# A change to a kernel

A Trainium2 kernel in Tile for eight cores. Each change is traced through the code before it is run; then its result is given, and at the end why.

## The inputs

From the reference program:

~~~python
kernel_name = 'mk_cond_seq_d2_seqx_r2_1871d7'
~~~

The reference program's inputs, by name, type and shape, before any split over the cores:

~~~text
x: bfloat16 [8, 512, 576]
cond_1152: bfloat16 [8, 576]
L0_cond_W_qkv: bfloat16 [576, 1728]
L0_cond_b_qkv: bfloat16 [1728]
L0_cond_W_proj: bfloat16 [576, 576]
L0_cond_b_proj: bfloat16 [576]
L0_cond_W_fc1: bfloat16 [576, 2304]
L0_cond_b_fc1: bfloat16 [2304]
L0_cond_W_fc2: bfloat16 [2304, 576]
L0_cond_b_fc2: bfloat16 [576]
L0_cond_W_ada: bfloat16 [576, 3456]
L0_cond_b_ada: bfloat16 [3456]
L1_cond_P: bfloat16 [576, 64]
L1_cond_W: bfloat16 [2016, 576]
L1_cond_b: bfloat16 [2016]
~~~

## The kernel

This version passes the check below. Parts that the changes do not touch are left out, as marked.

~~~python
import numpy as np
import concourse.bass as bass
from concourse import mybir
from concourse.libnrt import (
    PhysicalAddress,
    get_dma_mask_from_physical,
    logical_to_physical_core_id,
)
BF = mybir.dt.bfloat16
F32 = mybir.dt.float32
U32 = mybir.dt.uint32
ALU = mybir.AluOpType
ACT = mybir.ActivationFunctionType
L, C, H, D, FF, R = 512, 576, 16, 36, 2304, 64
NV = 2016
EPS = 1e-6
def input_shard_spec():
    return {
        "x": (("core_a", "core_b", "hbm"), None, None),
        "L1_cond_W": (("core_a", "core_b", "hbm"), None),
        "L1_cond_b": (("core_a", "core_b", "hbm"),),
    }
def _kw(j):
    return 128 if j < 4 else 64
def _kb(j):
    return 128 if j < 4 else 65
def kernel(tc, ins, outs):
    nc = tc.nc
    V, S, G, T = nc.vector, nc.scalar, nc.gpsimd, nc.tensor
# ... lines 30 to 40 left out
    TAGS = {"hT": "a", "x3T": "a", "Wqkv": "h", "W2": "h", "W1": "i", "gath2": "i", "qkd": "j", "gath0": "j",
            "WadaA": "k", "gath1": "k", "xh": "l", "xh2": "l", "x2pT": "l", "WLT": "lt", "mrow": "lt", "zr": "lt", "x3": "b", "oT": "b", "ob": "o2", "va": "o2"}
    ET = mybir.EngineType
    with (
# ... lines 45 to 50 left out
        tc.tile_pool(name="dr", bufs=1, space=bass.MemoryType.DRAM) as dp,
    ):
        def wt(shape, dt, name):
            return wp.tile(shape, dt, name=name, tag=TAGS.get(name, name))
        def halves(ap):
            return ap.rearrange("p (n c) -> p n c", n=2)
# ... lines 57 to 65 left out
        off_s = wt([64, 1], U32, "off_s")
        WadaA = wt([128, 5, 2 * C], BF, "WadaA")
        WadaS = wt([128, 5, 288], BF, "WadaS")
        Wqkv = wt([128, 5, 3 * C], BF, "Wqkv")
        Wpr = wt([128, 5, C], BF, "Wpr")
        b2b = wt([128, C], BF, "b2b")
        P = wt([128, 5, R], BF, "P")
        WL = wt([126, 2, C], BF, "WL")
        WLT = wt([128, 5, 252], BF, "WLT")
        def load_w(t, w, b, c0, c1, o, eng):
            n = c1 - c0
            eng.dma_start(out=t[:, 0:4, o:o + n], in_=w[0:512, c0:c1].rearrange("(k p) c -> p k c", p=128))
            eng.dma_start(out=t[0:64, 4, o:o + n], in_=w[512:576, c0:c1])
            eng.dma_start(out=t[64:65, 4, o:o + n], in_=b[c0:c1].rearrange("(o c) -> o c", o=1))
# ... lines 80 to 87 left out
        for k in range(0, 4, 2):
            nc.sync.dma_start(out=WadaA[:, k:k + 2, :], in_=wada[k * 128:(k + 2) * 128, 0:2 * C].rearrange("(k p) c -> p k c", p=128))
        nc.sync.dma_start(out=WadaA[0:64, 4, :], in_=wada[512:576, 0:2 * C])
        nc.sync.dma_start(out=WadaA[64:65, 4, :], in_=bada[0:2 * C].rearrange("(o c) -> o c", o=1))
        load_w(Wqkv, wqkv, bqkv, 0, C, 0, nc.sync)
        load_w(Wqkv, wqkv, bqkv, C, 2 * C, C, nc.sync)
# ... lines 94 to 112 left out
        def pad(name, n=1, bufs=2, dt=F32):
            if name not in pads:
                pads[name] = [0, []]
                for b in range(bufs):
                    t = wp.tile([128, n, 128], dt, name="%s_%d" % (name, b))
                    G.memset(t[:], 0.0)
                    pads[name][1].append(t)
            e = pads[name]
            e[0] += 1
            return e[1][e[0] % len(e[1])]
        for nm, n, bufs, dt in (("Gram", 1, 1, F32), ("Gramh", 1, 1, BF), ("Wh", 2, 2, BF), ("t1h", 1, 1, BF), ("cth", 1, 1, BF)):
            pad(nm, n, bufs, dt)
        PT = wt([128, 640], F32, "PT")
# ... lines 126 to 130 left out
        pcol = pb.tile([128, 5, 8], F32, name="pcol", tag="qr")
        V.memset(pcol[:, 4, :], 0.0)
        def dummy(n):
            for _ in range(n):
                wrm = pmm.tile([128, 512], F32, name="wrm", tag="mm")
                T.matmul(wrm[:, 0:256], lhsT=ones_b[:], rhs=ones_b[:, None, :].broadcast_to([128, 2, 128]), start=True, stop=True)
        CP = 640
# ... lines 138 to 140 left out
        def ln_stats(src, t0, nt, sl):
            for t in range(t0, t0 + nt):
                for g in range(2):
                    V.bn_stats(st[:, sl + t, g, :], src[:, t, g * 288:(g + 1) * 288])
                V.bn_aggr(mv[:, sl + t, :], st[:, sl + t, :, :])
                V.tensor_scalar(rs[:, sl + t:sl + t + 1], mv[:, sl + t, 1:2], EPS, None, ALU.add)
        def ln_rs(t0, nt, sl):
            a, b = sl + t0, sl + t0 + nt
            G.tensor_tensor(rs[:, a:b], rs[:, a:b], mhalf[:, 0:nt], ALU.pow)
        sm = wt([128, 8, 3], F32, "sm")
        def ln_stats_act(src, t, nt, sl):
            jka = s2.tile([128, C], BF, name="jka", bufs=1)
            i = sl + t
            S.activation(jka[:], src[:, t, :], ACT.Copy, accum_out=sm[:, i, 0:1])
            S.activation(sm[:, i, 1:2], sm[:, i, 0:1], ACT.Copy, scale=-1.0 / C)
            S.activation(jka[:], src[:, t, :], ACT.Square, bias=sm[:, i, 1:2], accum_out=sm[:, i, 2:3])
            S.activation(rs[:, i:i + 1], sm[:, i, 2:3], ACT.Copy, scale=1.0 / C, bias=EPS)
            S.activation(mv[:, i, 0:1], sm[:, i, 0:1], ACT.Copy, scale=1.0 / C)
        def ln_norm(dst, src, t0, nt, sl):
            for t in range(t0, t0 + nt):
                V.tensor_scalar(dst[:, t, :], src[:, t, :], mv[:, sl + t, 0:1], rs[:, sl + t:sl + t + 1], ALU.subtract, ALU.mult)
        ada = wt([128, 6, 5], F32, "ada")
        def mod_T(dst, src, t0, nt, s_sc, s_sh, j, two=False):
            w = _kw(j)
            pt = pa.tile([128, L], BF, name="ptr", tag="ss") if two else pmm.tile([128, L], BF, name="ptr", tag="mm")
            for t in range(nt):
                T.transpose(pt[0:w, t * 128:(t + 1) * 128], src[:, t0 + t, j * 128:j * 128 + w], idb)
            d_ = dst[0:w, j, t0 * 128:(t0 + nt) * 128]
            def evac(on_act):
                if on_act:
                    S.activation(d_, pt[0:w, 0:nt * 128], ACT.Identity, scale=ada[0:w, s_sc, j:j + 1], bias=ada[0:w, s_sh, j:j + 1])
                else:
                    V.tensor_scalar(d_, pt[0:w, 0:nt * 128], ada[0:w, s_sc, j:j + 1], ada[0:w, s_sh, j:j + 1], ALU.mult, ALU.add)
            return evac
        idb = conb[:, 0:128]
        idf = con[:, 0:128]
        id64 = con[0:64, 0:64]
        mSU = con[0:64, 128:192]
        mN = con[0:64, 192:256]
        xh = wt([128, 4, C], BF, "xh")
        def q(t, i=0):
            return t[0:64, i, 0:64]
        def mmq(out, lt, li, rt, ri):
            T.matmul(out, lhsT=lt[:, li, :], rhs=rt[:, ri, 0:64], start=True, stop=True)
        def psq(name, n=1):
            return pb.tile([128, n, 64], F32, name=name, tag="qr")
        U = wt([128, 5, 128], BF, "U")
        UT = wt([64, C], BF, "UT")
        UTs = wt([128, C], BF, "UTs")
        Gf = wt([128, C], BF, "Gf")
        Ar = wt([64, 64], F32, "Ar")
        jk = wt([64, 64], F32, "jk")
        gok = wt([128, 2], F32, "gok")
        G.memset(gok[:], 0.0)
        def qr_steps(NH=3, NF=2, NSW=9, NSH=5, LS=4):
            pG = psq("pG")
            for j in range(5):
                T.matmul(pG[0:64, 0], lhsT=P[0:_kw(j), j, :], rhs=P[0:_kw(j), j, :], start=(j == 0), stop=(j == 4))
            Gm = pad("Gram")
            V.tensor_copy(q(Gm), pG[0:64, 0])
            Gh = pad("Gramh")
            V.tensor_copy(q(Gh), q(Gm))
            dg = wt([64, 1], F32, "dg")
            V.tensor_tensor_reduce(out=jk[:], in0=q(Gm), in1=id64, scale=1.0, scalar=0.0, op0=ALU.mult, op1=ALU.add, accum_out=dg[:])
            G.tensor_tensor(dg[:], dg[:], mhalf[0:64, 0:1], ALU.pow)
            yield
            pt = pb.tile([64, 640], BF, name="ppt", tag="qr")
            for j in range(5):
                w = _kw(j)
                T.transpose(pt[:, j * 128:j * 128 + w], P[0:w, j, :], idb[0:w, 0:w])
            S.activation(PT[0:64, 0:C], pt[:, 0:C], ACT.Copy)
            Wb = pad("Wh")
            V.tensor_scalar(q(Wb, 0), id64, dg[:], None, ALU.mult)
            V.tensor_scalar(q(Wb, 1), id64, dg[:], None, ALU.mult)
            yield
            for it in range(NH + NF):
                h = "h" if it < NH else ""
                p1 = psq("p1")
                mmq(p1[:, 0], Gh if h else Gm, 0, Wb, 1)
                t1 = pad("t1" + h)
                V.tensor_copy(q(t1), p1[0:64, 0])
                yield
                p2 = psq("p2")
                mmq(p2[:, 0], Wb, 1, t1, 0)
                ct = pad("ct" + h)
                V.tensor_tensor(q(ct), p2[0:64, 0], mN, ALU.mult)
                if it == NH + NF - 1:
                    jg = wt([64, 64], F32, "jg")
                    V.scalar_tensor_tensor(jg[:], id64, -0.5, q(ct), ALU.mult, ALU.add)
                    gn = wt([64, 4], F32, "gn")
                    V.tensor_tensor_reduce(out=jg[:], in0=jg[:], in1=jg[:], scale=1.0, scalar=0.0, op0=ALU.mult, op1=ALU.add, accum_out=gn[:, 0:1])
                yield
                pw = psq("pw", 2)
                mmq(pw[:, 1], Wb, 0, ct, 0)
                Wn = pad("Wh" if it < NH - 1 else "Wb")
                mmq(pw[:, 0], ct, 0, Wb, 0)
                V.scalar_tensor_tensor(Wn[0:64, :, 0:64], Wb[0:64, :, 0:64], 1.5, pw[0:64], ALU.mult, ALU.subtract)
                Wb = Wn
                yield
            Q1 = wt([64, 2, 64], F32, "Q1")
            pu = psq("pu", 6)
            T.matmul(pu[:, 5], lhsT=Wb[:, 1, :], rhs=PT[:, 0:64], start=True, stop=True)
            for j in range(5):
                T.matmul(pu[:, j], lhsT=PT[:, j * 128:(j + 1) * 128], rhs=Wb[:, 1, 0:64], start=True, stop=True)
            V.tensor_copy(Q1[:], pu[0:64, 0:6:5, :])
            V.tensor_copy(U[:, :, 0:64], pu[:, 0:5, :])
            yield
            put = pb.tile([128, 640], BF, name="put", tag="qr")
            for j in range(5):
                T.transpose(put[:, j * 128:(j + 1) * 128], U[:, j, :], idb)
            V.tensor_copy(UT[:], put[0:64, 0:C])
            VV = Q1
            d0 = wt([64, 1], F32, "d0")
            V.tensor_tensor_reduce(out=jk[:], in0=Q1[:, 0, :], in1=id64, scale=1.0, scalar=0.0, op0=ALU.mult, op1=ALU.add, accum_out=d0[:])
            d = d0
            for it in range(NSW + 1):
                sg = qp.tile([64, 1], F32, name="sg")
                V.tensor_scalar(sg[:], d[:], 0.0, 2.0, ALU.is_ge, ALU.mult)
                if it == NSW:
                    V.tensor_scalar(sg[:], sg[:], -1.0, None, ALU.add)
                    G.tensor_tensor(gn[:, 1:2], d[:], dprev[:], ALU.subtract)
                    G.tensor_tensor(gn[:, 1:2], gn[:, 1:2], gn[:, 1:2], ALU.mult)
                    G.tensor_tensor(gn[:, 2:3], d[:], d[:], ALU.mult)
                    break
                u = qp.tile([64, 1], F32, name="u")
                V.scalar_tensor_tensor(u[:], sg[:], -1.0, d[:], ALU.add, ALU.add)
                h = "h" if it < NSH else ""
                Us, LT = pad("Us" + h), pad("LT" + h)
                V.reciprocal(u[:], u[:])
                V.scalar_tensor_tensor(q(Us), VV[:, 0, :], u[:], mSU, ALU.mult, ALU.mult)
                V.tensor_tensor(q(LT), VV[:, 1, :], mSU, ALU.mult)
                yield 1.6
                pv2 = psq("pv2", 2)
                mmq(pv2[:, 0], LT, 0, Us, 0)
                mmq(pv2[:, 1], Us, 0, LT, 0)
                dprev = d
                d = qp.tile([64, 1], F32, name="d")
                V.tensor_tensor_reduce(out=jk[:], in0=pv2[0:64, 0], in1=id64, scale=-1.0, scalar=d0[:], op0=ALU.mult, op1=ALU.add, accum_out=d[:])
                VV = qp.tile([64, 2, 64], F32, name="VV")
                V.tensor_tensor(VV[:], Q1[:], pv2[0:64], ALU.subtract)
            V.tensor_scalar(UTs[0:64, :], UT[:], sg[:], None, ALU.mult)
            Au = pad("t1")
            B, N, Zs = pad("Gram"), pad("ct"), pad("Us")
            EF = pad("Wb")
            N2 = pad("Us")
            SC = 2.0 ** -LS
            V.scalar_tensor_tensor(q(Au), Ar[:], SC, mSU, ALU.mult, ALU.mult)
            yield 1.2
            pAT = pb.tile([128, 128], F32, name="pAT", tag="qr")
            T.transpose(pAT[:], Au[:, 0, :], idf)
            V.tensor_tensor(q(B), q(Au), pAT[0:64, 0:64], ALU.subtract)
            yield 1.2
            pN = psq("pN")
            mmq(pN[:, 0], B, 0, B, 0)
            V.tensor_copy(q(N), pN[0:64, 0])
            yield 1.2
            pN2 = psq("pN2")
            mmq(pN2[:, 0], N, 0, N, 0)
            V.tensor_copy(q(N2), pN2[0:64, 0])
            V.tensor_tensor_reduce(out=jg[:], in0=q(N2), in1=q(N2), scale=1.0, scalar=0.0, op0=ALU.mult, op1=ALU.add, accum_out=gn[:, 3:4])
            G.tensor_scalar(gn[:, 0:1], gn[:, 0:1], 1e-6, None, ALU.is_le)
            G.tensor_scalar(gn[:, 1:2], gn[:, 1:2], 2.5e-11, None, ALU.is_le)
            G.tensor_scalar(gn[:, 2:3], gn[:, 2:3], 4e-10, None, ALU.is_ge)
            G.tensor_scalar(gn[:, 3:4], gn[:, 3:4], 0.0015, None, ALU.is_le)
            G.tensor_tensor(gn[:, 0:2], gn[:, 0:2], gn[:, 2:4], ALU.mult)
            G.tensor_tensor(gok[0:64, 1:2], gn[:, 0:1], gn[:, 1:2], ALU.mult)
            yield 1.2
            pN3 = psq("pN3")
            mmq(pN3[:, 0], N, 0, N2, 0)
            N3 = wt([64, 64], F32, "N3")
            V.tensor_copy(N3[:], pN3[0:64, 0])
            ev = wt([64, 64], F32, "ev")
            V.tensor_scalar(ev[:], N3[:], -1.0 / 720, None, ALU.mult)
            V.scalar_tensor_tensor(ev[:], q(N2), 1.0 / 24, ev[:], ALU.mult, ALU.add)
            V.scalar_tensor_tensor(ev[:], q(N), -0.5, ev[:], ALU.mult, ALU.add)
            V.scalar_tensor_tensor(q(Zs), N3[:], -1.0 / 5040, id64, ALU.mult, ALU.add)
            V.scalar_tensor_tensor(q(Zs), q(N2), 1.0 / 120, q(Zs), ALU.mult, ALU.add)
            V.scalar_tensor_tensor(q(Zs), q(N), -1.0 / 6, q(Zs), ALU.mult, ALU.add)
            yield 2.4
            pod = psq("pod")
            mmq(pod[:, 0], B, 0, Zs, 0)
            V.tensor_tensor(q(EF, 0), ev[:], pod[0:64, 0], ALU.subtract)
            V.tensor_tensor(q(EF, 1), ev[:], pod[0:64, 0], ALU.add)
            yield 1.2
            for it in range(LS):
                pe = psq("pe", 2)
                mmq(pe[:, 0], EF, 1, EF, 0)
                mmq(pe[:, 1], EF, 0, EF, 1)
                E2 = pad("Wb")
                V.scalar_tensor_tensor(E2[0:64, :, 0:64], EF[0:64, :, 0:64], 2.0, pe[0:64], ALU.mult, ALU.add)
                EF = E2
                yield 1.2
            Fs = pad("Gramh")
            V.tensor_copy(q(Fs), q(EF, 1))
            for n in range(2):
                cs = slice(n * 288, (n + 1) * 288)
                pg = pb.tile([128, 512], F32, name="pg", tag="qr")
                T.matmul(pg[:, 0:288], lhsT=Fs[:, 0, :], rhs=UTs[:, cs], start=True, stop=True)
                V.tensor_scalar(Gf[0:64, cs], pg[0:64, 0:288], sg[:], None, ALU.mult)
                yield 1.2
        qr_it = qr_steps()
        due = [0.0, 1.0]
        def qr(n=1):
            for _ in range(n):
                due[:] = [0.0, next(qr_it, None) or 0.7]
        def tick(us):
            due[0] += us
            if due[0] >= due[1]:
                qr()
        dummy(11)
        scT = wt([128, 5], BF, "scT")
        V.memset(scT[:], 1.0)
        scF = wt([128, 5, 8], F32, "scF")
        sce = wt([128, 5, 8], F32, "sce")
        scP = wt([128, 5, 2, 8], BF, "scP")
        for j in range(5):
            T.matmul(pcol[0:_kw(j), j, :], lhsT=call[:, j * 128:j * 128 + _kw(j)], rhs=idb[0:8, 0:8], start=True, stop=True)
        S.activation(sce[:], pcol[:], ACT.Exp, scale=-1.0)
        ln_stats_act(xt, 3, 1, 0)
        ln_stats(xt, 0, 1, 0)
        V.tensor_copy(con[:], conb[:])
        V.tensor_scalar(sce[:], sce[:], 1.0, None, ALU.add)
        V.reciprocal(sce[:], sce[:])
        V.tensor_tensor(scF[:], pcol[:], sce[:], ALU.mult)
        S.activation(scT[:, 0:4], scF[:, 0:4, bass.ds(pid, 1)].rearrange("p k o -> p (k o)"), ACT.Copy)
        S.activation(scT[0:64, 4:5], scF[0:64, 4, bass.ds(pid, 1)], ACT.Copy)
        ln_stats(xt, 1, 1, 0)
        ln_rs(0, 2, 0)
        ln_stats(xt, 2, 1, 0)
        ln_rs(2, 2, 0)
        ln_norm(xh, xt, 0, 4, 0)
        dummy(8)
        qr()
        dummy(13)
        G.tensor_copy(scP[:, :, 0, :], scF[:])
        G.tensor_tensor(scP[:, :, 1, :], scF[:], scP[:, :, 0, :], ALU.subtract)
        G.memset(scP[64:65, 4, 0, :], 1.0)
        G.memset(scP[64:65, 4, 1, :], 0.0)
        ptrs = [pa.tile([128, 4, 512], BF, name="ptr4", tag="ss"), pa.tile([128, 4, 512], BF, name="ptr4", tag="ss")]
        def x_tr(t):
            for j in range(5):
                w = _kw(j)
                T.transpose(ptrs[j % 2][0:w, j // 2, t * 128:(t + 1) * 128], xh[:, t, j * 128:j * 128 + w], idb)
        pda = pmm.tile([128, 2, 5], F32, name="pada", tag="mm")
        def pada(k):
            for s_ in range(2):
                for j in range(5):
                    w = _kw(j)
                    T.matmul(pda[0:w, s_, j:j + 1], lhsT=WadaA[0:_kb(k), k, s_ * C + j * 128:s_ * C + j * 128 + w],
                             rhs=scT[0:_kb(k), k:k + 1], start=False, stop=False)
        T.matmul(pda[:].rearrange("p s j -> p (s j)"), lhsT=ones_b[:], rhs=zb[:], start=True, stop=False)
        pada(0)
        pada(1)
        x_tr(0)
        x_tr(1)
        pada(2)
        x_tr(2)
        dummy(3)
        x_tr(3)
        pada(3)
        pada(4)
        T.matmul(pda[:].rearrange("p s j -> p (s j)"), lhsT=ones_b[:], rhs=zb[:], start=False, stop=True)
        dummy(5)
        due[0] = -1.5
        V.tensor_copy(ada[:, 0, :], pda[:, 0, :])
        V.tensor_scalar(ada[:, 1, :], pda[:, 1, :], 1.0, None, ALU.add)
        for j in range(5):
            w = _kw(j)
            if j % 2:
                S.activation(hT[0:w, j, :], ptrs[1][0:w, j // 2, :], ACT.Identity, scale=ada[0:w, 1, j:j + 1], bias=ada[0:w, 0, j:j + 1])
            else:
                V.tensor_scalar(hT[0:w, j, :], ptrs[0][0:w, j // 2, :], ada[0:w, 1, j:j + 1], ada[0:w, 0, j:j + 1], ALU.mult, ALU.add)
        for nm, n, bufs in (("Wb", 2, 2), ("t1", 1, 1), ("ct", 1, 1)):
            pad(nm, n, bufs)
        qkd = wt([128, 9, L], BF, "qkd")
        qkp = [wt([128, 8, L], BF, "qp"), wt([128, 8, L], BF, "kp")]
        nd = 0
        def qk_chunk(m, on_act):
            pq = pmm.tile([128, L], F32, name="pq", tag="mm")
            for k in range(5):
                T.matmul(pq[:], lhsT=Wqkv[0:_kb(k), k, m * 128:(m + 1) * 128], rhs=hT[0:_kb(k), k, :], start=(k == 0), stop=(k == 4))
                tick(0.3)
            if on_act:
                S.activation(qkd[:, m, :], pq[:], ACT.Copy)
            else:
                V.tensor_copy(qkd[:, m, :], pq[:])
            for sec in range(2):
                for h in range(H):
                    r0 = sec * C + 36 * h
                    a, b = max(r0, m * 128), min(r0 + 36, (m + 1) * 128)
                    if a < b:
                        p = 64 * (h % 2) + a - r0
                        eng = nc.sync if nonlocal_nd[0] % 3 else nc.gpsimd
                        nonlocal_nd[0] += 1
                        eng.dma_start(out=qkp[sec][p:p + b - a, h // 2, :], in_=qkd[a - m * 128:b - m * 128, m, :])
        nonlocal_nd = [0]
        va = wt([128, 4, H, 37], BF, "va")
        o = wt([128, 4, CP], BF, "o")
        def v_tile(t, n):
            pv = pmm.tile([128, 512], F32, name="pv", tag="mm")
            for k in range(5):
                T.matmul(pv[:, 0:288], lhsT=hT[0:_kb(k), k, t * 128:(t + 1) * 128],
                         rhs=Wqkv[0:_kb(k), k, 2 * C + n * 288:2 * C + (n + 1) * 288], start=(k == 0), stop=(k == 4))
            tick(0.7)
            V.tensor_copy(va[:, t, 8 * n:8 * n + 8, 0:36], pv[:, 0:288].rearrange("p (h d) -> p h d", d=36))
        qT, kT = qkp
        HQ = 256
        pTs = {}
        rcs = wt([128, 16, 2, 2, 1], F32, "rcs")
        rflat = rcs[:].rearrange("p u t e o -> p (u t e o)")
        def scores(u, dm=0):
            hf, hp = divmod(u, 8)
            q0 = hf * HQ
            pT = s2.tile([128, 2, 2, 2, HQ], BF, name="pT", bufs=5)
            pTs[u] = pT
            for kk in range(2):
                ps = pa.tile([128, 2, 2, HQ], F32, name="ps", tag="ss")
                for i in range(2):
                    kt = 2 * kk + i
                    for e in range(2):
                        T.matmul(ps[:, e, i, :], lhsT=kT[64 * e:64 * e + 36, hp, kt * 128:(kt + 1) * 128],
                                 rhs=qT[64 * e:64 * e + 36, hp, q0:q0 + HQ], start=True, stop=True)
                S.activation(pT[:, kk], ps[:], ACT.Exp, scale=1.0 / 6.0)
                if kk == 0:
                    dummy(dm)
            tick(0.6)
        def values(u, tk=True):
            hf, hp = divmod(u, 8)
            pT = pTs.pop(u)
            po = pmm.tile([128, 2, 2, 37], F32, name="po", tag="mm")
            for qt in range(2):
                for e in range(2):
                    for kt in range(4):
                        T.matmul(po[:, qt, e, :], lhsT=pT[:, kt // 2, e, kt % 2, qt * 128:(qt + 1) * 128],
                                 rhs=va[:, kt, 2 * hp + e, :], start=(kt == 0), stop=(kt == 3))
            if tk:
                tick(0.4)
            rc = rcs[:, u]
            V.reciprocal(rc, po[:, :, :, 36:37])
            V.tensor_tensor(o[:, 2 * hf:2 * hf + 2, hp * 72:(hp + 1) * 72].rearrange("p t (e d) -> p t e d", e=2),
                            po[:, :, :, 0:36], rc.broadcast_to([128, 2, 2, 36]), ALU.mult)
        vmy = wt([8, 252], F32, "vmy")
        amy = wt([8, 288], BF, "amy")
        vd = dp.tile([64 + 8 * NV + 64, 1], F32, name="vd")
        ad = dp.tile([8, 8, 288], BF, name="ad")
        vbody = vd[64:64 + 8 * NV, :].rearrange("(b r f) o -> b r (f o)", b=8, r=8)
        zz = wt([1, 64], F32, "zz")
        ga = wt([128, C], BF, "ga")
        gm = wt([128, C], BF, "gm")
        mrow_ = []
        def slice_w():
            for j0, j1 in ((0, 3), (3, 5)):
                pwl = pmm.tile([128, 3, 252], BF, name="pwl", tag="mm")
                for j in range(j0, j1):
                    for t in range(2):
                        T.transpose(pwl[0:_kw(j), j - j0, t * 126:(t + 1) * 126], WL[:, t, j * 128:j * 128 + _kw(j)], idb[0:126, 0:126])
                if j0 == 0:
                    V.tensor_copy(WLT[:, 0:3, :], pwl[:])
                else:
                    V.tensor_copy(WLT[:, 3, :], pwl[:, 0, :])
                    V.tensor_copy(WLT[0:64, 4, :], pwl[0:64, 1, :])
        def slice_a():
            pas = pmm.tile([8, 288], F32, name="pas", tag="mm")
            for k in range(5):
                T.matmul(pas[:], lhsT=scP[0:_kb(k), k, 0, :], rhs=WadaS[0:_kb(k), k, :], start=(k == 0), stop=(k == 4))
            V.tensor_copy(amy[:], pas[:])
        def slice_v():
            pvl = pmm.tile([128, 2, 16], F32, name="pvl", tag="mm")
            for t in range(2):
                for k in range(5):
                    T.matmul(pvl[0:126, t, :], lhsT=WLT[0:_kb(k), k, t * 126:(t + 1) * 126], rhs=scP[0:_kb(k), k, :, :], start=(k == 0), stop=(k == 4))
            vlo = wt([126, 2, 8], F32, "vlo")
            V.tensor_copy(vlo[:], pvl[0:126, :, 8:16])
            vsum = wt([126, 2, 8], F32, "vsum")
            V.tensor_tensor(vsum[:], pvl[0:126, :, 0:8], vlo[:], ALU.add)
            return vsum
        def slice_v2(vsum):
            pvt = pmm.tile([8, 256], F32, name="pvt", tag="mm")
            for t in range(2):
                T.transpose(pvt[:, t * 128:t * 128 + 126], vsum[:, t, :], idf[0:126, 0:126])
            V.tensor_copy(vmy[:].rearrange("p (t f) -> p t f", t=2), pvt[:].rearrange("p (t f) -> p t f", t=2)[:, :, 0:126])
            G.memset(zz[:], 0.0)
            nc.sync.dma_start(out=vd[0:64, :].rearrange("n o -> o n"), in_=zz[:])
            nc.sync.dma_start(out=vd[64 + 8 * NV:, :].rearrange("n o -> o n"), in_=zz[:])
            S.activation(off_s[:], off_a[:, bass.ds(pid, 1)], ACT.Copy)
            cvc = tc.collective(replica_groups=[list(range(8))], shared_outs=[vbody, ad[:]], sems=2)
            cv = cvc.__enter__()
            na = cv.remote_dma_broadcast_einops(ad[:], amy[:], remote_sem=cv.sems[1], repeat="R p f -> S p R f")
            nv = cv.remote_dma_broadcast_einops(vbody, vmy[:], remote_sem=cv.sems[0], repeat="R p f -> S p R f")
            def done():
                cv.wait_inc(cv.sems[1], na, acquire=[ad[:]])
                cv.wait_inc(cv.sems[0], nv, acquire=[vbody])
                cvc.__exit__(None, None, None)
            cv_done.append(done)
        cv_done = []
        def rows_in():
            cv_done[0]()
            mrow = wt([15, 128], BF, "mrow")
            G.memset(mrow[:], 0.0)
            mrow_.append(mrow)
            adr = ad[bass.ds(pid_sp, 1), :, :].rearrange("b r f -> b (r f)")
            amr = adr[:, C:4 * C].rearrange("o (s c) -> o s c", s=3)
            for s_ in range(3):
                nc.sync.dma_start(out=mrow[4 * s_:4 * s_ + 4, :], in_=amr[0, s_, 0:512].rearrange("(j p) -> j p", p=128))
            nc.sync.dma_start(out=mrow[12:15, 0:64], in_=amr[0, :, 512:576])
            nc.sync.dma_start(out=ga[:], in_=adr[:, 0:C].broadcast_to([128, C]))
            nc.sync.dma_start(out=gm[:], in_=adr[:, 3 * C:4 * C].broadcast_to([128, C]))
            nc.sync.dma_start(out=b2b[:], in_=ins["L0_cond_b_fc2"].rearrange("(o c) -> o c", o=1).broadcast_to([128, C]))
            G.indirect_dma_start(out=Ar[:], out_offset=None, in_=vd[:, :],
                                 in_offset=bass.IndirectOffsetOnAxis(ap=off_s[:, 0:1], axis=0))
        def scale_wpr(k):
            G.tensor_tensor(Wpr[0:_kb(k), k, :], Wpr[0:_kb(k), k, :], ga[0:_kb(k), :], ALU.mult)
        def mlp_cols():
            mrow = mrow_[0]
            pmc = pmm.tile([128, 15], BF, name="pmc", tag="mm")
            T.transpose(pmc[:], mrow[:], idb[0:15, 0:15])
            V.tensor_copy(ada[:, 3:6, 0:4], pmc[:, 0:12].rearrange("p (s j) -> p s j", s=3))
            V.tensor_copy(ada[:, 3:6, 4], pmc[:, 12:15])
            G.tensor_scalar(ada[:, 4, :], ada[:, 4, :], 1.0, None, ALU.add)
        qk_chunk(0, True)
        G.memset(U[:], 0.0)
        for nm, dt in (("Ush", BF), ("LTh", BF), ("Us", F32), ("LT", F32)):
            pad(nm, 1, 2, dt)
        qk_chunk(4, False)
        qk_chunk(5, True)
        slice_a()
        qk_chunk(1, False)
        slice_w()
        qk_chunk(6, True)
        scores(0)
        vsum = slice_v()
        v_tile(0, 0)
        scores(8)
        slice_v2(vsum)
        qk_chunk(2, False)
        scores(1)
        G.memset(va[:, :, :, 36:37], 1.0)
        v_tile(1, 0)
        v_tile(2, 0)
        scores(9)
        v_tile(3, 0)
        qk_chunk(7, False)
        scores(2)
        values(0)
        values(8)
        scores(10)
        qk_chunk(3, True)
        G.memset(UTs[64:128, :], 0.0)
        G.memset(Gf[64:128, :], 0.0)
# ... lines 590 to 631 left out
        def o_tr(t, on_act):
            pt = pmm.tile([128, 5, 128], BF, name="pot", tag="mm")
            for j in range(5):
                T.transpose(pt[:, j, :], o[:, t, j * 128:(j + 1) * 128], idb)
            if on_act:
                S.activation(oT[:, t], pt[:], ACT.Copy)
            else:
                V.tensor_copy(oT[:, t], pt[:])
        def proj(t, ns=(0, 1)):
            for n in ns:
                cs = slice(n * 288, (n + 1) * 288)
                pp = pmm.tile([128, 512], F32, name="pp", tag="mm")
                for k in range(5):
                    T.matmul(pp[:, 0:288], lhsT=oT[0:_kb(k), t, k, :], rhs=Wpr[0:_kb(k), k, cs],
                             start=(k == 0), stop=(k == 4))
                V.tensor_tensor(x2[:, t, cs], pp[:, 0:288], xt[:, t, cs], ALU.add)
        def x2b(t0, t1):
            for t in range(t0, t1):
                G.tensor_tensor(x2p[:, t, :], x2[:, t, :], b2b[:], ALU.add)
# ... lines 651 to 684 left out
        def fc1(hf, m):
            a, b = hf * HQ, (hf + 1) * HQ
            p1 = pmm.tile([128, 2, HQ], F32, name="pf1", tag="mm")
            for i in range(2):
                for k in range(5):
                    T.matmul(p1[:, i, :], lhsT=W1[0:_kb(k), k, (m + i) * 128:(m + i + 1) * 128], rhs=h2T[0:_kb(k), k, a:b],
                             start=(k == 0), stop=(k == 4))
            tick(1.3)
            S.activation(gT[:, m:m + 2, a:b], p1[:], ACT.Gelu_apprx_tanh)
        def modt_b(j0, j1):
            for j in range(j0, j1):
                mod_T(h2T, xh2, 2, 2, 4, 3, j)(False)
        after = {2: lambda: ln_norm(xh2, x2, 2, 2, 4), 8: lambda: modt_b(0, 1), 10: lambda: modt_b(1, 2), 12: lambda: modt_b(2, 3), 14: lambda: modt_b(3, 5)}
# ... lines 698 to 702 left out
        def guard_a():
            G.tensor_scalar(rok[:, 0], rflat, 1e-15, None, ALU.is_ge)
            G.tensor_scalar(rok[:, 1], rflat, 1e15, None, ALU.is_le)
        def guard_b():
            V.tensor_tensor_reduce(out=rok[:, 0], in0=rok[:, 0], in1=rok[:, 1], scale=1.0, scalar=0.0, op0=ALU.mult, op1=ALU.add, accum_out=gok[:, 0:1])
            pfl = pb.tile([1, 2], F32, name="pfl", tag="qr")
            T.matmul(pfl[:], lhsT=ones_f[:], rhs=gok[:], start=True, stop=True)
            fl = wt([1, 2], F32, "fl")
            V.tensor_copy(fl[:], pfl[:])
            V.tensor_tensor(fl[:, 0:1], fl[:, 0:1], fl[:, 1:2], ALU.add)
            V.tensor_scalar(flag[:], fl[:, 0:1], 128 * 64 + 63.5, None, ALU.is_lt)
# ... lines 714 to 717 left out
        def careful_qr():
            Gm, t1, ct, Wb = (pads[n][1][0] for n in ("Gram", "t1", "ct", "Wb"))
            pG = psq("pG")
            for j in range(5):
                T.matmul(pG[0:64, 0], lhsT=P[0:_kw(j), j, :], rhs=P[0:_kw(j), j, :], start=(j == 0), stop=(j == 4))
            V.tensor_copy(q(Gm), pG[0:64, 0])
            dg = wt([64, 1], F32, "dg")
# ... lines 725 to 729 left out
            with tc.For_i(0, 40):
# ... lines 731 to 739 left out
                pwt = pb.tile([128, 128], F32, name="pwt", tag="qr")
# ... lines 741 to 749 left out
            put = pb.tile([128, 640], BF, name="put", tag="qr")
            for j in range(5):
                T.transpose(put[:, j * 128:(j + 1) * 128], U[:, j, :], idb)
            V.tensor_copy(UT[:], put[0:64, 0:C])
            d = wt([64, 2], F32, "d0")
            sg = wt([64, 2], F32, "sgc")
            VV = qp.tile([64, 2, 64], F32, name="VV")
# ... lines 757 to 774 left out
            EF = Wb
            V.scalar_tensor_tensor(q(t1), Ar[:], 2.0 ** -10, mSU, ALU.mult, ALU.mult)
            pAT = pb.tile([128, 128], F32, name="pAT", tag="qr")
            T.transpose(pAT[:], t1[:, 0, :], idf)
            B, N = Gm, ct
# ... lines 780 to 801 left out
            for n in range(2):
                cs = slice(n * 288, (n + 1) * 288)
                pg = pb.tile([128, 512], F32, name="pg", tag="qr")
                T.matmul(pg[:, 0:288], lhsT=Fs[:, 0, :], rhs=UTs[:, cs], start=True, stop=True)
                V.tensor_scalar(Gf[0:64, cs], pg[0:64, 0:288], sg[:, 0:1], None, ALU.mult)
        def flat(ap):
            return ap.rearrange("p o c -> p (o c)")
        def attention_max():
            with tc.For_i(0, 8) as hp:
                with tc.For_i(0, 4) as t:
                    kq = s2.tile([128, 4, 512], BF, name="pT", bufs=5)
# ... lines 813 to 816 left out
                    for e in range(2):
                        pr = slice(64 * e, 64 * e + 36)
                        ps = pmm.tile([128, L], F32, name="psm", tag="mm")
                        T.matmul(ps[:], lhsT=kq[pr, 1, 0:128], rhs=kq[pr, 0, :], start=True, stop=True)
                        mx = s2.tile([128, 2], F32, name="mx")
                        V.tensor_reduce(out=mx[:, 0:1], in_=ps[:], axis=mybir.AxisListType.X, op=ALU.max)
                        V.tensor_scalar(mx[:, 1:2], mx[:, 0:1], -1.0 / 6.0, None, ALU.mult)
                        px_ = s2.tile([128, 4, 512], BF, name="pT", bufs=5)
                        S.activation(px_[:, 0, :], ps[:], ACT.Exp, scale=1.0 / 6.0, bias=mx[:, 1:2])
                        pt = pmm.tile([128, 4, 128], BF, name="ptm", tag="mm")
                        for k in range(4):
                            T.transpose(pt[:, k, :], px_[:, 0, k * 128:(k + 1) * 128], idb)
                        V.tensor_copy(px_[:, 1, :], pt[:].rearrange("p k q -> p (k q)"))
                        po = pmm.tile([128, 37], F32, name="pom", tag="mm")
# ... lines 831 to 834 left out
        def careful_mlp():
            with tc.For_i(0, 4) as t:
                pt = pmm.tile([128, 5, 128], BF, name="pot", tag="mm")
                for j in range(5):
                    T.transpose(pt[:, j, :], flat(o[:, bass.ds(t, 1), j * 128:(j + 1) * 128]), idb)
                V.tensor_copy(oT[:, 0], pt[:])
                for n in range(2):
                    cs = slice(n * 288, (n + 1) * 288)
                    pp = pmm.tile([128, 512], F32, name="pp", tag="mm")
                    for k in range(5):
                        T.matmul(pp[:, 0:288], lhsT=oT[0:_kb(k), 0, k, :], rhs=Wpr[0:_kb(k), k, cs], start=(k == 0), stop=(k == 4))
                    V.tensor_tensor(flat(x2[:, bass.ds(t, 1), cs]), pp[:, 0:288], flat(xt[:, bass.ds(t, 1), cs]), ALU.add)
            for t in range(4):
# ... lines 848 to 851 left out
            with tc.For_i(0, 4) as t:
                pt = pmm.tile([128, 5, 128], BF, name="pot", tag="mm")
                for j in range(5):
                    w = _kw(j)
                    T.transpose(pt[0:w, j, :], flat(xh2[:, bass.ds(t, 1), j * 128:j * 128 + w]), idb)
                for j in range(5):
                    w = _kw(j)
                    V.tensor_scalar(h2T[0:w, j, bass.ds(t * 128, 128)], pt[0:w, j, :], ada[0:w, 4, j:j + 1], ada[0:w, 3, j:j + 1], ALU.mult, ALU.add)
            with tc.For_i(0, 18) as m:
                p1 = pmm.tile([128, L], F32, name="pf1", tag="mm")
                for k in range(5):
                    T.matmul(p1[:], lhsT=W1[0:_kb(k), k, bass.ds(m * 128, 128)], rhs=h2T[0:_kb(k), k, :], start=(k == 0), stop=(k == 4))
                S.activation(flat(gT[:, bass.ds(m, 1), :]), p1[:], ACT.Gelu_apprx_tanh)
        pfs = {}
        def fc2_mm(t, n, mid=None):
            if (t, n) not in pfs:
                pfs[t, n] = pa.tile([128, 512], F32, name="pf2", tag="ss")
            for k in range(18):
                T.matmul(pfs[t, n][:, 0:288], lhsT=gT[:, k, t * 128:(t + 1) * 128], rhs=W2[:, k, n * 288:(n + 1) * 288], start=(k == 0), stop=(k == 17))
                if mid and k in mid:
                    mid[k]()
# ... lines 873 to 893 left out
        def fc2(t, n, mid=None):
            fc2_mm(t, n, mid)
            fc2_ev(t, n)
        def fc2_ev(t, n):
            cs = slice(n * 288, (n + 1) * 288)
            V.tensor_tensor(x3[:, t, cs], pfs[t, n][:, 0:288], gm[:, cs], ALU.mult)
            V.tensor_tensor(x3[:, t, cs], x3[:, t, cs], x2p[:, t, cs], ALU.add)
        def rot_a1(t):
            pt = pmm.tile([128, 2, 128], BF, name="px", tag="mm")
            for j in range(2):
                T.transpose(pt[:, j, :], x3[:, t, j * 128:(j + 1) * 128], idb)
            S.activation(x3T[:, t, 0:2], pt[:], ACT.Copy)
        def rot_a2(t):
            pt = pmm.tile([128, 3, 128], BF, name="px", tag="mm")
            for j in range(2, 5):
                T.transpose(pt[:, j - 2, :], x3[:, t, j * 128:(j + 1) * 128], idb)
            S.activation(x3T[:, t, 2:5], pt[:], ACT.Copy)
        def rot_a(t):
            pt = pmm.tile([128, 5, 128], BF, name="px", tag="mm")
            for j in range(5):
                T.transpose(pt[:, j, :], x3[:, t, j * 128:(j + 1) * 128], idb)
            S.activation(x3T[:, t], pt[:], ACT.Copy)
        def rot_b(t):
            pz = pmm.tile([128, 128], F32, name="pz", tag="mm")
            for j in range(5):
                T.matmul(pz[:], lhsT=U[:, j, :], rhs=x3T[:, t, j, :], start=(j == 0), stop=(j == 4))
            V.tensor_copy(zT[:, t, :], pz[:])
        def rot_c(t):
            for n in range(2):
                cs = slice(n * 288, (n + 1) * 288)
                pr = pmm.tile([128, 512], F32, name="pr", tag="mm")
                T.matmul(pr[:, 0:288], lhsT=zT[:, t, :], rhs=Gf[:, cs], start=True, stop=True)
                V.tensor_tensor(ob[:, t, cs], pr[:, 0:288], x3[:, t, cs], ALU.add)
# ... lines 927 to 929 left out
        G.memset(zr[:, 128:384], 0.0)
        G.tensor_copy(zr[:, 0:128], idb)
        G.memset(x3T[64:128, 3:4, 4, :], 0.0)
        def x2p_T(t):
            pt = pmm.tile([128, 5, 128], BF, name="px", tag="mm")
            for j in range(5):
                T.transpose(pt[0:_kw(j), j, :], x2p[:, t, j * 128:j * 128 + _kw(j)], idb)
            S.activation(x2pT[:, t - 3, 0:4], pt[:, 0:4], ACT.Copy)
            S.activation(x2pT[0:64, t - 3, 4], pt[0:64, 4], ACT.Copy)
        def fc2_T(t, a, n, mid):
            ts_ = slice(t * 128 + a, t * 128 + a + n)
            i = 0
            for j in range(5):
                w = _kw(j)
                pf = pa.tile([128, 128], F32, name="pft", tag="ss")
                d_ = pf[0:w, 0:n]
# ... lines 946 to 951 left out
        def rot_T(t, a, n, dst):
# ... lines 953 to 955 left out
            def ident(p, j):
                c0 = j * 128 - parts[p][0]
                T.matmul(prs[p][0:n, c0:c0 + _kw(j)], lhsT=x3T[:, t, j, sl], rhs=idb[:, 0:_kw(j)], start=False, stop=False)
            def first():
                pz = pmm.tile([128, 128], F32, name="pz", tag="mm")
                prs.extend(pmm.tile([128, 512], F32, name="pr", tag="mm") for _ in parts)
                def zmm(j):
                    T.matmul(pz[:, 0:n], lhsT=U[:, j, :], rhs=x3T[:, t, j, sl], start=(j == 0), stop=(j == 4))
                def opened(p):
                    T.matmul(prs[p][0:n, 0:parts[p][1]], lhsT=x3T[:, t, parts[p][2], sl], rhs=zr[:, 0:parts[p][1]], start=True, stop=False)
# ... lines 966 to 973 left out
            def second():
                for p, (c0, w, j0, j1) in enumerate(parts):
                    T.matmul(prs[p][0:n, 0:w], lhsT=zT[:, t, sl], rhs=Gf[:, c0:c0 + w], start=False, stop=True)
                    if p == 0:
                        S.activation(dst[:, c0:c0 + w], prs[p][0:n, 0:w], ACT.Copy)
                    else:
                        V.tensor_copy(dst[:, c0:c0 + w], prs[p][0:n, 0:w])
            return first, second
# ... lines 982 to 987 left out
        def send(cc, t):
            k0, nk, src_, gt = pieces[t]
            for arm in tc.SwitchCoreId([ET.Pool, ET.SP]):
                rank = arm.logical % 8
                root = logical_to_physical_core_id(arm.logical - rank, arm.node_id_4, trn_type="TRN2")
                if rank == 0:
# ... lines 994 to 1001 left out
                    nc.sync.dma_start(out=out[1:8, k0:k0 + nk, :].rearrange("b p c -> p b c"), in_=gt)
                else:
                    pa_ = PhysicalAddress.from_phys(root, node_id=arm.node_id_4)
                    cc.remote_dma(gt[:, rank - 1, :], src_, remote_sem=cc.sems[t],
# ... lines 1006 to 1026 left out
~~~

## The check

Each version is built for the chip and then run in the instruction-level simulator with its race detector on. The run must end, and the outputs must be finite and agree with the reference within bounds. A version can fail by a data race, a semaphore race, a deadlock, NaN or inf, wrong values, a read of memory that it has not written, or a refusal by the build. The simulator fills memory that was never written with NaN and refuses most reads of bytes that still belong to an earlier tile. Tile gives a tile its slot at its first write; tiles of one tag take their slots in the order in which the code first writes them, while other ready work may be reordered; a deadlock over slots is found when the kernel is built. The race detector takes semaphore waits and drains, with what follows from them, as order. Queue order serves between TensorE's matmuls and transposes, except in the row-tile case below; on another engine it does not order a compute instruction's write after an earlier compute instruction's read, whatever the distance. It also counts as data races, when nothing orders them, two engines on one PSUM bank and 32-partition quadrant, reads included; two matmuls from different row tiles of one tiling mode into one bank and quadrant; and two Pool instructions in which different Q7 cores both read or both write the same 16 partitions, the cores being counted from each operand's start partition. A wait on an engine's compute instruction covers its earlier compute instructions. Most reads of SBUF or PSUM bytes last written under another tensor's name are refused, padding included.

## Change 1, to the kernel above

~~~diff
--- before.py
+++ after.py
@@ -379,14 +379,16 @@
         ptrs = [pa.tile([128, 4, 512], BF, name="ptr4", tag="ss"), pa.tile([128, 4, 512], BF, name="ptr4", tag="ss")]
         def x_tr(t):
             for j in range(5):
-                w = _kw(j)
-                T.transpose(ptrs[j % 2][0:w, j // 2, t * 128:(t + 1) * 128], xh[:, t, j * 128:j * 128 + w], idb)
+                w = 64 if (t, j) == (3, 4) else 128
+                T.transpose(ptrs[j % 2][0:w, j // 2, t * 128:(t + 1) * 128], xhf[:, t * C + j * 128:t * C + j * 128 + w], idb)
         pda = pmm.tile([128, 2, 5], F32, name="pada", tag="mm")
+        wadaf = WadaA[:].rearrange("p k c -> p (k c)")
+        xhf = xh[:].rearrange("p t c -> p (t c)")
         def pada(k):
             for s_ in range(2):
                 for j in range(5):
-                    w = _kw(j)
-                    T.matmul(pda[0:w, s_, j:j + 1], lhsT=WadaA[0:_kb(k), k, s_ * C + j * 128:s_ * C + j * 128 + w],
+                    w = 64 if (s_, j, k) == (1, 4, 4) else 128
+                    T.matmul(pda[0:w, s_, j:j + 1], lhsT=wadaf[0:_kb(k), k * 2 * C + s_ * C + j * 128:k * 2 * C + s_ * C + j * 128 + w],
                              rhs=scT[0:_kb(k), k:k + 1], start=False, stop=False)
         T.matmul(pda[:].rearrange("p s j -> p (s j)"), lhsT=ones_b[:], rhs=zb[:], start=True, stop=False)
         pada(0)
~~~

### Trace

1. The hunk's parts:
   - `x_tr` sets `w` to 128 for every `j`, with 64 only at `(t, j) == (3, 4)`. It reads the flat view `xhf` and writes `ptrs`, PSUM tag "ss".
   - New names are `wadaf` (view of `WadaA`, [128, 5*1152 = 5760]) and `xhf` (view of `xh`, [128, 4*576 = 2304]).
   - `pada` sets `w` to 128 except at `(s_, j, k) == (1, 4, 4)`. It reads `wadaf` and writes `pda`, PSUM tag "mm". No pool, tag, semaphore or DMA changes.

2. Are the names defined when used? `x_tr` mentions `xhf` before its assignment, but its first call, `x_tr(0)`, comes after `pada(0)`, and both views are set by then. The views are contiguous merges of free dimensions, so dim 0 still carries the partitions. That is closed by `xhf = xh[:].rearrange("p t c -> p (t c)")`.

3. `x_tr` by hand.
   - t=0, j=0: columns 0..127, as before.
   - t=0, j=4: columns 512..639, so 64 of them are token tile 1's first columns.
   - t=2, j=4: 1664..1791, where 1728..1791 belong to tile 3.
   - t=3, j=4: 2240..2303 with w=64, which ends exactly at 2304.
   All of `xh` is written by `ln_norm(xh, xt, 0, 4, 0)` earlier, and Tile tracks that dependency. No unwritten bytes are read here.

4. Do the added rows of `ptrs` do harm? `ptrs[0][64:128, 2, ...]` receives finite foreign values. [128, 4, 512] BF is 4096 bytes, two banks, with index 2 at the start of the second. The readers use `ptrs[0][0:w, j // 2, :]` with `w = _kw(j)`, which is 64 at j=4. The extra rows are never read, and rows 64..127 at t=3 stay unwritten and unread. The transposes do not accumulate, so this half is harmless.

5. `pada`, s_=0, j=4: columns k*1152+512 .. k*1152+639. The upper 64 are the same k's s_=1 columns, on the same `0:_kb(k)` partitions, which the loads cover. For k=4 that is 65 partitions, covered by `WadaA[0:64, 4, :]` and `WadaA[64:65, 4, :]`. Written data.

6. `pada`, s_=1, j=4: columns k*1152+1088 .. k*1152+1215. The upper 64 are the first 64 columns of k+1.
   - k=0: columns 1088..1215, in chunk 1 from 1152; chunks 0 and 1 come from the first DMA on all 128 partitions.
   - k=1: into chunk 2, loaded on 128 partitions by the second DMA.
   - k=2: into chunk 3, the same DMA.
   - k=4: w=64, ending at 5760, in bounds.

7. k=3 remains. Columns are 4544..4671, and chunk 4 starts at 4608, so 4608..4671 are chunk 4. Partitions are `0:_kb(3)` = 0..127. Who writes chunk 4 on partitions 65..127? The printed loads are `out=WadaA[0:64, 4, :]` and `out=WadaA[64:65, 4, :]` only, reaching partition 64. Every original read of chunk 4 used `_kb(4)` = 65, so nothing there needed filling. Lines 80 to 87 and 94 to 112 are left out; no printed line shows a memset of those rows. The read therefore covers 63 partitions by 64 columns of never-written bytes, which hold NaN.

8. Does the NaN stay confined? Stationary columns 64..127 feed output rows 64..127 of `pda[:, 1, 4]`; rows 0..63 use written columns. `V.tensor_scalar(ada[:, 1, :], pda[:, 1, :], 1.0, None, ALU.add)` reads all 128 partitions, so NaN enters `ada[64:128, 1, 4]`. The use at j=4 is `ada[0:w, 1, j:j + 1]` with w=64, so the output itself need not become NaN. That does not rescue the version: the matmul operand is already an unwritten read.

9. Accumulation in `pda`: the opening matmul has `start=True` on all 128 rows and ten columns, giving zeros. Later ones use `start=False`, which the Trainium skill says adds where the written bit is set. The wider rows have been opened, so the sole trouble there is the operand. Finite garbage at `pda[64:128, 0, 4]` is copied into `ada[64:128, 0, 4]` and unused at w=64.

10. Weighing: the transposes are sound, and so are chunks 0, 1, 2 and 4 of `pada`. The k=3, s_=1, j=4 matmul reads `WadaA` partitions 65..127 of chunk 4, unwritten by any printed line, on every schedule. The forecast is a refused read of never-written memory, met at that matmul; a NaN report is the nearest other form. Only an unseen fill of those rows would change this.

Verdict before the run: it reads memory that it has not written, or goes out of bounds (chance of passing: 7 in 100).

### Result

The version read memory that it had not written, or went out of bounds.

~~~text
concourse.bass_interp.WorkerFailure: Worker process crashed during simulation: 1 (exit code 1), 2 (exit code 1), 3 (exit code 1), 4 (exit code 1), 5 (exit code 1), 6 (exit code 1), 7 (exit code 1), 8 (exit code 1)
Worker 1 raised RuntimeError: Attempt to read data for sbuf tensor WadaA_124 (id: 12) accessed memory that's partially uninitialized
(The other workers' errors are in this exception's `raised`, and on stderr.)
~~~

## Trying a fix

Step 7 already found this fault. `WadaA_124` in the message is the tile `WadaA`; the matmul at k=3, s_=1, j=4 takes flat columns 4544..4671, of which 4608..4671 are chunk 4, loaded only on partitions 0..64 by the printed lines.

~~~diff
--- before.py
+++ after.py
@@ -388,5 +388,5 @@
             for s_ in range(2):
                 for j in range(5):
-                    w = 64 if (s_, j, k) == (1, 4, 4) else 128
+                    w = 64 if (s_, j) == (1, 4) and k >= 3 else 128
                     T.matmul(pda[0:w, s_, j:j + 1], lhsT=wadaf[0:_kb(k), k * 2 * C + s_ * C + j * 128:k * 2 * C + s_ * C + j * 128 + w],
                              rhs=scT[0:_kb(k), k:k + 1], start=False, stop=False)
~~~

At k=3 the slice now ends at column 4607, inside chunk 3, which is loaded on all 128 partitions. Widths stay 128 elsewhere except at k=4, where 64 was already used. Rows 64..127 of `pda[:, 1, 4]` were opened with zeros, so skipping two chunks there leaves finite, unused sums. No space or tile is added. The remaining risk is a second fault in the widened transposes, whose inputs `ln_norm` writes in full. Chance of passing: 94 in 100.

The patched version passed the check.

The pass confirms that the k = 3 spill was the fault and that the widened transposes run; the patched version was not run on a chip. The patch cures the fault by dropping the read of unwritten bytes, and adds no order. It gives up one widened window, at k = 3, s_ = 1, j = 4, and keeps every other. The printed code shows no second place to mend.

## Why change 1 failed

A matmul reads its whole stationary window over the partitions it names, and the check refuses unwritten bytes even where only unused output rows would receive them. Before the change, `w = _kw(j)` ended every j = 4 window inside its own chunk, so chunk 4 was read only through `_kb(4)` = 65 partitions.

On a chip the stray bytes would enter only output rows 64 to 127 of `pda[:, 1, 4]`, since each stationary column feeds its own output row. `hT` uses `ada[0:w, 1, j:j + 1]` with w = 64 there, so the printed consumers would ignore them (not run).

The trace in hindsight. The forecast was right, and step 7 decided it. Step 6's spills at k = 0, 1, 2 and step 3's end at 2304 also hold, and the patched version keeps both kinds of access. Steps 7 and 10 left open a fill in the omitted lines. The message names the tile but no bytes; the patched version drops only the spill at k = 3 and passes, and together they close that doubt. Step 8's tracing of NaN into `ada[64:128, 1, 4]` and no further fits the printed reads but was not run.

To carry over. When a matmul's stationary window is widened through a flattened view, work out which chunk the extra columns fall in, and compare the partitions of the read with those that earlier loads or fills of that chunk write, above all beside a short last chunk.
